# A change to a kernel

A Trainium2 kernel in raw Bass. Each change is traced through the code before it is run; then its result is given, and at the end why.

## The inputs

The reference program's inputs, by name, type and shape:

~~~text
x: float32 [8, 128, 128]
ctx_1024: float32 [8, 77, 128]
mask_1x1xSxS2_bk1: bool [1, 1, 128, 77]
L0_attn_ln_gamma: float32 [128]
L0_attn_ln_beta: float32 [128]
L0_attn_w_qkv: float32 [128, 384]
L0_attn_b_qkv: float32 [384]
L0_attn_w_out: float32 [128, 128]
L0_attn_b_out: float32 [128]
L0_xattn_Wq: float32 [128, 128]
L0_xattn_Wkv: float32 [128, 256]
L0_xattn_Wp: float32 [128, 128]
L0_xattn_bp: float32 [128]
L0_xattn_ln_g: float32 [8]
L0_xattn_ln_b: float32 [8]
L0_ffn_gate_w: float32 [8, 128]
L0_ffn_down_w: float32 [8, 64, 128]
L0_ffn_down_b: float32 [8, 64]
L0_ffn_up_w: float32 [8, 128, 64]
L0_ffn_up_b: float32 [8, 128]
L1_attn_ln_w: float32 [128]
L1_attn_ln_b: float32 [128]
L1_attn_r_w1: float32 [128, 64]
L1_attn_r_b1: float32 [64]
L1_attn_r_w2: float32 [64, 1]
L1_attn_r_b2: float32 [1]
L1_attn_Wq: float32 [128, 128]
L1_attn_bq: float32 [128]
L1_attn_Wk: float32 [128, 128]
L1_attn_bk: float32 [128]
L1_attn_Wv: float32 [128, 128]
L1_attn_bv: float32 [128]
L1_attn_Wo: float32 [128, 128]
L1_attn_bo: float32 [128]
L1_attn_in_w: float32 [128, 512]
L1_attn_conv_w: float32 [256, 4]
L1_attn_conv_b: float32 [256]
L1_attn_xproj_w: float32 [256, 40]
L1_attn_dt_w: float32 [8, 256]
L1_attn_dt_b: float32 [256]
L1_attn_A_log: float32 [256, 16]
L1_attn_Dp: float32 [256]
L1_attn_out_w: float32 [256, 128]
L1_xattn_W_q: float32 [128, 128]
L1_xattn_W_k: float32 [128, 128]
L1_xattn_W_v: float32 [128, 128]
L1_xattn_W_o: float32 [128, 128]
L1_ffn_gate_w: float32 [128, 8]
L1_ffn_Wg: float32 [8, 128, 256]
L1_ffn_Wu: float32 [8, 128, 256]
L1_ffn_Wd: float32 [8, 256, 128]
~~~

## The kernel

This version passes the check below. Parts that the changes do not touch are left out, as marked.

~~~python
from contextlib import ExitStack
import math
import numpy as np
import concourse.bass as bass
from concourse import mybir
F32 = mybir.dt.float32
BF16 = mybir.dt.bfloat16
U8 = mybir.dt.uint8
ALU = mybir.AluOpType
ACT = mybir.ActivationFunctionType
AX = mybir.AxisListType
B, T, D = 8, 128, 128
H, HD = 16, 8
G = 4
J = H // G
NU = B * G
NC = 77
VW = 32
HB = B // 2
E0, BN = 8, 64
KSEL = T // 4
TS = T - KSEL
DC, DS, DTR = 4, 16, 8
DIN = 2 * D
NH = DIN // 128
# ... lines 26 to 31 left out
class Ring:
    def __init__(self, banks, full, copied, jobs):
        self.banks, self.full, self.copied, self.jobs = banks, full, copied, jobs
        self.index = {name: n for n, name in enumerate(jobs)}
        self.filled = self.emptied = 0
    def fill(self, pe, name):
        n, size = self.filled, len(self.banks)
        assert self.jobs[n] == name, (self.jobs[n], name)
        if n >= size:
            pe.wait_ge(self.copied, n - size + 1)
        self.filled += 1
        return self.banks[n % size]
    def take(self, reader, name):
        n = self.emptied
        assert self.jobs[n] == name, (self.jobs[n], name)
        reader.wait_ge(self.full, n + 1)
        self.emptied += 1
        return self.banks[n % len(self.banks)]
    def wait_copied(self, eng, *names):
        eng.wait_ge(self.copied, max(self.index[n] for n in names) + 1)
    def drain(self, pe):
        if self.filled:
            pe.wait_ge(self.copied, self.filled)
# ... lines 55 to 67 left out
class Attention:
    def __init__(self, sem, name, nk, scale, kM, V, Wo, XB, Xout, masked=False):
        self.nk, self.scale, self.kM, self.V = nk, scale, kM, V
# ... lines 71 to 82 left out
        self.proj_ready = sem(f"{name}_proj_ready")
# ... lines 84 to 109 left out
            else:
                pe.wait_ge(self.max_ready if before == "max" else self.exp_ready, G * k + slot + 1)
# ... lines 112 to 121 stand in the diff
    with ctx:
        _build(nc, ctx, a, out)
def _build(nc, ctx, a, out):
# ... lines 125 to 128 left out
    PS = ctx.enter_context(nc.psum_tensor("PS", [128, 8, 512], F32))
    ident = sb("ident", [128, 128])
    identb = sb("identb", [128, 128], BF16)
    after = sb("after", [128, 128])
# ... lines 133 to 136 left out
    headmask = sb("headmask", [128, J])
    spread8 = sb("spread8", [E0, E0 * BN])
    BT = sb("BT", [128, NH * B * TS // 256, DS])
# ... lines 140 to 151 left out
    ctxN = sb("ctxN", [128, B, D])
    untransposed = sb("untransposed", [128, 12 * D])
    W5 = untransposed[:, 0:4 * D].rearrange("p (i n) -> p i n", i=4)
    W5T = sb("W5T", [128, 4, D])
# ... lines 156 to 171 left out
    X = [sb(f"X{i}", [128, B, D]) for i in range(2)]
# ... lines 173 to 175 left out
    ctxT = sb("ctxT", [128, B, NC])
    qT = sb("qT", [128, B, T])
    big = sb("big", [128, J * B * T + B * H * VW])
# ... lines 179 to 187 left out
    att = sb("att", [128, 2 * H * T])
# ... lines 189 to 192 left out
    R = sb("R", [128, B, D]); st = sb("st", [128, B, 6]); mv = sb("mv", [128, B, 2]); ve = sb("ve", [128, B]); rstd = sb("rstd", [128, B])
# ... lines 194 to 198 left out
    aring = Ring([0, 1, 2, 3], sem("act_bank_full"), sem("act_bank_copied"), ACT_JOBS)
    dring = Ring([4, 5, 6, 7], sem("dve_bank_full"), sem("dve_bank_copied"), DVE_JOBS)
# ... lines 201 to 203 left out
    def event(name):
        if name not in ev:
            ev[name] = sem(name)
        return ev[name]
    at1 = Attention(sem, "at1", T, 1 / math.sqrt(HD), kM1, V1, Wo1[:], XB, X[1])
    at2 = Attention(sem, "at2", NC, math.sqrt(HD), kM2, V2, Wp2[:], XB, X[0])
    at5 = Attention(sem, "at5", NC, 1 / math.sqrt(HD), kM5, V5, W5T[:, 3, :], X[0], X[1], masked=True)
# ... lines 211 to 215 left out
    def bank4(i, p=128):
        return PS[0:p, i, :].rearrange("p (b t) -> p b t", b=4)
# ... lines 218 to 267 left out
    W768 = B * TS
    du = untransposed[:].rearrange("p (h n) -> p h n", h=NH)
    xc = V2full[:, 0:NH * W768].rearrange("p (h n) -> p h n", h=NH)
    zs = V2full[:, NH * W768:2 * NH * W768].rearrange("p (h n) -> p h n", h=NH)
    delta = big[:, 0:2 * W768].rearrange("p (h n) -> p h n", h=NH)
    def spare(t):
        return t[:].rearrange("p b d -> p (b d)")[:, 0:W768]
    dA = [big[:, (2 + i) * W768:(3 + i) * W768] for i in range(2)] + [untransposed[:, 0:W768]]
    PSflat = PS[:].rearrange("p k n -> p (k n)")
    ypieces = [(0, 0, 512), (0, 512, 768), (1, 0, 256), (1, 256, 768)]
    dBu = [PSflat[:, (4 + 2 * i) * 512:(4 + 2 * i) * 512 + W768] for i in range(2)]
# ... lines 279 to 287 stand in the diff
    WvM = kM2flat[:, 256:256 + J * D].rearrange("p (j d) -> p j d", j=J)
    jmask = kM2flat[:, 768:768 + J * HD]
    Csb = [kM2flat[:, 2 * W768:3 * W768], spare(XH), spare(xT)]
    NCS = len(Csb)
    W384 = HB * TS
    sp_exp = big[:, 2 * W768:4 * W768].rearrange("p (h n) -> p h n", h=NH)
    sp_log = att[:, 2560:2560 + NH * W768].rearrange("p (h n) -> p h n", h=NH)
    XI = big[:, 4 * B * T:8 * B * T].rearrange("p (s b n) -> p b s n", s=2, b=B)
    zerob = sb("zerob", [128, 1], BF16)
    acc = untransposed[:].rearrange("p (h c n) -> p h c n", h=NH, c=2)
    chosenT = sb("chosenT", [128, B, KSEL])
    hrT = big[0:D // 2, 2 * B * T:3 * B * T].rearrange("p (b t) -> p b t", b=B)
    Srow = big[:, 0:B * T].rearrange("p (b t) -> p b t", b=B)
    scol = sb("scol", [128, B]); masks = V2full[:, 2 * NH * W768:2 * NH * W768 + B * T]
    lower = masks.bitcast(BF16)[:, 0:B * T].rearrange("p (b t) -> p b t", b=B); equal = masks.bitcast(BF16)[:, B * T:2 * B * T].rearrange("p (b t) -> p b t", b=B)
    sel = sb("sel", [128, B]); unsel = sb("unsel", [128, B]); cumU = sb("cumU", [128, B])
    pos = sb("pos", [128, B]); posa = sb("posa", [128, B])
    Perm = X[0]; PermT = masks.rearrange("p (b t) -> p b t", b=B)
# ... lines 306 to 312 stand in the diff
    Crows = att[DTR + DS:NPROJ, 0:W768]
    Cdram = nc.dram_tensor("Cdram", [DS, W768], F32, kind="Internal").ap()
# ... lines 315 to 327 left out
    def _(sp):
# ... lines 329 to 334 left out
        for s in range(DS):
            if s >= NCS:
                sp.wait_ge(event("hC_ready"), NH * (s - NCS + 1))
            sp.dma_start(Csb[s % NCS], Cdram[s:s + 1, :].to_broadcast([128, W768])).then_inc(event(f"C{s % NCS}_loaded"), 16)
# ... lines 339 to 348 left out
    def _(pool):
# ... lines 350 to 364 left out
        affine(ident[:], ALU.not_equal, [[-1, 128]]).then_inc(const_ready, 1)
# ... lines 366 to 405 left out
        def key_squares():
            dring.wait_copied(pool, "kv.3")
            P_.tensor_tensor(out=sq[0:NC], in0=qc[0:NC], in1=qc[0:NC], op=ALU.mult).then_inc(event("k_sq"), 1)
# ... lines 409 to 416 left out
        def residual1():
            loaded(pool, "x0", "x1", "a1")
            step(P_.tensor_tensor(out=XB[:], in0=X[0][:], in1=X[0][:], op=ALU.add))
            P_.tensor_tensor(out=XB[:], in0=XB[:], in1=wide(bo1), op=ALU.add).then_inc(at1.xb_ready, 1)
        def residual2():
            loaded(pool, "l2")
            P_.tensor_tensor(out=XB[:], in0=X[1][:], in1=wide(bp2), op=ALU.add).then_inc(at2.xb_ready, 1)
# ... lines 424 to 429 left out
        pool.wait_ge(aring.full, aring.index["k2.1"] + 1)
# ... lines 431 to 440 left out
        P_.memset(att[32:64, 0:W768], 1.0).then_inc(event("proj_ones"), 1)
# ... lines 442 to 471 left out
    def _(act):
        A_ = nc.scalar.activation
        def step(ins):
            act.wait_ge(act_step.sem, act_step.then(ins))
        def copy_out(name, dst, view, func=ACT.Identity, **kw):
            A_(dst, view(aring.take(act, name)), func, **kw).then_inc(aring.copied, 1)
        def masked(name, dst, view, scale, shift):
# ... lines 479 to 482 left out
            ins.then_inc(aring.copied, 1)
# ... lines 484 to 487 left out
        def half(t, c):
            return t[:, c * HB:(c + 1) * HB, :]
        def attention_scalar(at, between):
# ... lines 491 to 498 left out
            for i in range(-1, B + 4):
                if 0 <= i < B:
                    exponentials(i, (0, 1))
                if 0 <= i - 1 < B:
# ... lines 503 to 505 left out
                    A_(outT[:], bank4(at.out_bank(i - 1)), ACT.Copy).then_inc(at.outT_copied, 1)
                if i < B + 2:
                    lo, hi = (0 if i + 1 < B else T), (2 * T if i >= 2 else T)
                    act.wait_ge(at.flipped_ready, i + 2)
                    A_(flipped[:, i % 2, lo:hi], PS[:, at.bank("flip", i), lo:hi], ACT.Copy).then_inc(at.flipped_copied, 1)
# ... lines 511 to 545 left out
        A_(hr0[:], hss[:], ACT.Sqrt, scale=1.0 / HD, bias=eps_col[:]).then_inc(event("q_std"), 1)
# ... lines 547 to 557 left out
        dring.wait_copied(act, "logits8")
        A_(e8[:], g8[:], ACT.Exp).then_inc(event("gate3_exp"), 1)
# ... lines 560 to 563 left out
        for c in range(2):
            copy_out(f"xnT.{c}", half(xT, c), bank4, scale=lnwb4[:, 0:1], bias=lnwb4[:, 1:2])
        for c in range(2):
            copy_out(f"router.{c}", half(hrT, c), lambda i: bank4(i, D // 2), ACT.Gelu_apprx_tanh, bias=rb1[:])
        def token_in(b):
# ... lines 569 to 575 stand in the diff
            token_in(b)
        loaded(act, "ssm")
        def first_tap(n):
            c, h = n // NH, n % NH
# ... lines 580 to 610 stand in the diff
            act.wait_ge(act_step.sem, sized)
            A_(sp_exp[:, :, w], sp_exp[:, :, w], ACT.Exp, scale=-1.0).then_inc(event("sp_exp"), 1)
        negated_exp(0)
        act.wait_ge(event("small_attention"), 1)
        A_(Pa[:], Pa[:], ACT.Exp, scale=1 / math.sqrt(HD)).then_inc(event("sp_exp"), 1)
        negated_exp(1)
        for c in range(2):
            w = slice(c * W384, (c + 1) * W384)
            act.wait_ge(event("sp_exp"), 2 * c + 1)
            A_(sp_log[:, :, w], sp_exp[:, :, w], ACT.Ln, bias=1.0).then_inc(event("sp_log"), 1)
# ... lines 621 to 635 stand in the diff
                act.wait_ge(event("delta_ready"), 2)
            if n == 2:
                act.wait_ge(event("duT_ready"), 2)
            if n >= NDA:
                act.wait_ge(event("h_ready"), n - NDA + 1)
            A_(dA[n % NDA].rearrange("p (b t) -> p b t", b=B)[:, :, 1:TS],
# ... lines 642 to 659 stand in the diff
            if NH * s + 3 < NH * DS:
                decay(NH * s + 3)
            if s + 2 < DS:
# ... lines 663 to 677 stand in the diff
            copy_out(f"q5.{c}", half(qT, c), bank4)
        attention_scalar(at5, {B + 1: lambda: copy_out("x5T.0", half(xT, 0), bank4)})
        for k in range(E1 * NI * 2):
            if k == NI * 2:
                dring.wait_copied(act, "logits6")
                A_(aff[:], aff[:], ACT.Exp).then_inc(event("aff_exp"), 1)
# ... lines 684 to 686 left out
            A_(silu6[k % 4], PS[:, k % 2, :], ACT.Silu).then_inc(event("silu_ready"), 1)
    @block.vector
    def _(dve):
        V_ = nc.vector
        def step(ins):
            dve.wait_ge(dve_step.sem, dve_step.then(ins))
        def take(name):
            return dring.take(dve, name)
        def bank_full(i, p=128, n=512):
            return PS[0:p, i, 0:n]
        def half(t, c):
            return t[:, c * HB:(c + 1) * HB, :]
# ... lines 699 to 721 left out
        def head_sums(rows, squares, sums):
            dve.wait_ge(event(squares), 1)
            V_.tensor_reduce(hss[0:rows], sq[0:rows].rearrange("p b (h d) -> p (b h) d", d=HD), axis=AX.X,
                             op=ALU.add).then_inc(event(sums), 1)
            dve.wait_ge(event(sums), 1)
            V_.tensor_scalar(hvar[0:rows], hss[0:rows], 1.0 / HD, EPS, ALU.mult, ALU.add).then_inc(event(sums), 1)
# ... lines 728 to 733 left out
        def attention_vector(at, between):
# ... lines 735 to 750 left out
            for i in range(-2, B + 4):
                ahead, done, added, left = i + 2 < B, 0 <= i - 1 < B, 0 <= i - 3 < B, 0 <= i - 4 < B
                b, n, r = i - 4, i - 1, i - 3
                if added:
                    dve.wait_ge(at.proj_ready, r + 1)
# ... lines 756 to 792 left out
                if added:
# ... lines 794 to 796 left out
                    V_.tensor_scalar(ve[:, r:r + 1], mv[:, r, 1:2], EPS, None, ALU.add).then_inc(at.eps_ready, 1)
# ... lines 798 to 816 left out
        V_.tensor_scalar(mb1[:], headmask[:], bqk1[:, 1:2], None, ALU.mult).then_inc(event("small"), 1)
        for p in range(4):
            kv = PS[0:NC, take(f"kv.{p}"), :].rearrange("p (b n) -> p b n", b=2)
            V_.tensor_copy(qc[0:NC, 2 * p:2 * p + 2, :], kv[:, :, 0:D])
            V_.tensor_copy(V2[:, 2 * p:2 * p + 2, :, 0:HD], kv[:, :, D:2 * D].rearrange("p b (h d) -> p b h d", h=H))\
                .then_inc(dring.copied, 1)
        for c in range(2):
            if c:
# ... lines 825 to 828 left out
                ins.then_inc(dring.copied, 1)
            i = take(f"v1.{c}")
            V_.tensor_tensor(V1[:, c * HB:(c + 1) * HB, :, 0:HD],
                             bank4(i).rearrange("p b (h d) -> p b h d", h=H),
                             bv1[:].rearrange("p (o h d) -> p o h d", o=1, h=H).to_broadcast([128, HB, H, HD]),
                             ALU.add).then_inc(dring.copied, 1)
        def weights2():
# ... lines 836 to 842 left out
            V_.tensor_scalar(sh2[:], headmask[:], gb2[:, 1:2], None, ALU.mult).then_inc(event("small"), 1)
# ... lines 844 to 857 left out
        for c in range(2):
            V_.tensor_copy(half(qc, c), bank4(take(f"q2.{c}"))).then_inc(dring.copied, 1)
        dring.wait_copied(dve, "q2.1")
        dve.wait_ge(aring.full, aring.index["k2.1"] + 1)
# ... lines 862 to 875 left out
        V_.tensor_scalar(g8[:], PS[0:8, i, 0:8], m8[:], 1.0 / T, ALU.subtract, ALU.mult).then_inc(dring.copied, 1)
        dve.wait_ge(dring.copied, dring.emptied)
# ... lines 878 to 892 left out
        V_.tensor_copy(cexp[:], PS[:, take("cexp"), 0:4 * B].rearrange("p (t b) -> p t b", t=4)).then_inc(dring.copied, 1)
        V_.tensor_copy(cT[0:E0], PS[0:8, take("cT"), 0:8]).then_inc(dring.copied, 1)
        dve.wait_ge(dring.copied, dring.emptied)
        for c in range(2):
            for t in range(4):
                aring.wait_copied(dve, f"hid.{t}.{c}")
# ... lines 899 to 904 left out
        for c in range(2):
# ... lines 906 to 914 left out
            V_.scalar_tensor_tensor(ve4[:, h], ve[:, h], EPS, mv[:, h, 1], ALU.mult, ALU.add).then_inc(event("ve4_ready"), 1)
# ... lines 916 to 920 left out
        for c in range(2):
            dve.wait_ge(event("rstd4_ready"), 2 + c + 1)
# ... lines 923 to 938 stand in the diff
        V_.tensor_tensor(lower, Srow, wide(scol[:], [128, B, T]), ALU.is_lt)
        for b in range(B):
            V_.scalar_tensor_tensor(equal[:, b, :], Srow[:, b, :], scol[:, b:b + 1], after[:], ALU.is_equal, ALU.mult)\
                .then_inc(event("compared"), 1)
        i = take("rank")
        V_.tensor_scalar(unsel[:], PS[:, i, 0:B], float(KSEL), None, ALU.is_ge).then_inc(event("unsel"), 1)
        V_.tensor_scalar(sel[:], PS[:, i, 0:B], float(KSEL), None, ALU.is_lt).then_inc(dring.copied, 1)
        i = take("cumU")
        V_.tensor_copy(cumU[:], PS[:, i, 0:B])
        V_.tensor_scalar(posa[:], PS[:, i, 0:B], -2.0, slot_base[:], ALU.mult, ALU.add).then_inc(dring.copied, 1)
        dve.wait_ge(dring.copied, dring.emptied)
        step(V_.tensor_tensor(posa[:], posa[:], sel[:], ALU.mult))
        step(V_.tensor_tensor(pos[:], cumU[:], posa[:], ALU.add))
        for c in range(2):
            V_.tensor_tensor(half(Perm, c), colnum[:].rearrange("p (o t) -> p o t", o=1).to_broadcast([128, HB, T]),
                             wide(pos[:, c * HB:(c + 1) * HB], [128, HB, T]), ALU.is_equal).then_inc(event("perm"), 1)
        loaded(dve, "l4", "ssm")
# ... lines 956 to 984 stand in the diff
            step(V_.tensor_scalar(delta[:, :, w], sp_exp[:, :, w], 1.0, -1.0, ALU.add, ALU.add))
            step(V_.tensor_tensor(delta[:, :, w], sp_exp[:, :, w], delta[:, :, w], ALU.subtract))
            V_.scalar_tensor_tensor(delta[:, :, w], PS[:, 4 + 2 * c:6 + 2 * c, 0:W384], 0.0, delta[:, :, w], ALU.max, ALU.add)\
                .then_inc(event("relu_added"), 1)
        remainders(0)
        dve.wait_ge(event("turned"), 1)
        V_.tensor_copy(BT[:], PS[:, 0, 0:NK * NPROJ].rearrange("p (k n) -> p k n", k=NK)[:, :, DTR:DTR + DS])\
            .then_inc(event("BT_copied"), 1)
# ... lines 993 to 995 left out
        for c in range(2):
            w = slice(c * W384, (c + 1) * W384)
            dve.wait_ge(event("sp_log"), c + 1)
            dve.wait_ge(event("relu_added"), c + 1)
# ... lines 1000 to 1008 stand in the diff
            V_.memset(dA[i].rearrange("p (b t) -> p b t", b=B)[:, :, 0:1], 0.0)
        def scan(m):
            dve.wait_ge(event("dBu_ready"), m + 1)
            dve.wait_ge(event("dA_ready"), m + 1)
            if m >= NHS:
# ... lines 1014 to 1021 stand in the diff
            if n == 8:
                dve.wait_ge(event("oa_ready"), 1)
                V_.reciprocal(rsa[:, 0:128], sums[:, 0:128])
            if n == 10:
# ... lines 1026 to 1031 stand in the diff
        dve.wait_ge(event(f"C{(DS - 1) % NCS}_loaded"), 16 * ((DS - 1) // NCS + 1))
        dve.wait_ge(event("h_ready"), n + 1)
        dve.wait_ge(event("hC_used"), n - NHC + 1)
        V_.tensor_tensor(hC[n % NHC], hst[n % NHS], Csb[(DS - 1) % NCS], ALU.mult).then_inc(event("last_hC_ready"), 1)
        dve.wait_ge(event("z_gate"), 1)
        xc_flat, zs_flat = (t.rearrange("p h n -> p (h n)") for t in (xc, zs))
        for k in range(3):
            n = slice(512 * k, 512 * k + 512)
            dve.wait_ge(event("hC_used"), NH * (DS - 1) + (1 if k == 0 else NH))
            V_.tensor_tensor(xc_flat[:, n], PSflat[:, n], zs_flat[:, n], ALU.mult).then_inc(event("y_gated"), 1)
        loaded(dve, "bc4")
        for c in range(2):
            V_.tensor_tensor(dpos[TS:T, c * HB:(c + 1) * HB, :],
                             PS[TS:T, take(f"dposA.{c}"), :].rearrange("p (b n) -> p b n", b=HB),
                             posbias[TS:T, :].rearrange("p (o n) -> p o n", o=1).to_broadcast([KSEL, HB, D]),
                             ALU.add).then_inc(dring.copied, 1)
        for c in range(2):
            V_.tensor_copy(dpos[0:TS, c * HB:(c + 1) * HB, :],
                           PS[0:TS, take(f"dposS.{c}"), :].rearrange("p (b n) -> p b n", b=HB)).then_inc(dring.copied, 1)
        for c in range(2):
            i = take(f"dl.{c}")
            V_.scalar_tensor_tensor(half(R, c), half(X[1], c), 2.0, bank4(i), ALU.mult, ALU.add).then_inc(dring.copied, 1)
            dve.wait_ge(dring.copied, dring.emptied)
# ... lines 1055 to 1059 left out
        V_.tensor_copy(half(xT, 1), bank4(take("x5T.1"))).then_inc(dring.copied, 1)
        dve.wait_ge(at5.x_ready, B)
        for e in range(E1 + 1):
# ... lines 1063 to 1072 left out
            if e == 0:
# ... lines 1074 to 1076 left out
                V_.tensor_tensor(aff[:], lg, wide(am[:], [128, B, E1]), ALU.subtract).then_inc(dring.copied, 1)
                dve.wait_ge(dring.copied, dring.emptied)
# ... lines 1079 to 1082 left out
            if e >= 1:
                p = e - 1
                for c in range(2):
                    dve.wait_ge(event("down_ready"), 2 * p + c + 1)
                    for b4 in range(HB):
# ... lines 1088 to 1090 left out
                        V_.scalar_tensor_tensor(R[:, b, :], PS[:, 4 + (2 * p + c) % 4, b4 * D:(b4 + 1) * D],
                                                aff[:, b, p:p + 1], (R if p else X[1])[:, b, :],
                                                ALU.mult, ALU.add).then_inc(event("summed"), 1)
# ... lines 1094 to 1099 left out
    def _(pe):
        M_ = nc.tensor.matmul
        def fill(ring, name):
            return ring.fill(pe, name)
        def half(t, c):
            return t[:, c * HB:(c + 1) * HB, :]
        def flat(ap):
            return ap.rearrange("p b t -> p (b t)")
        def keep_busy(bank, n):
            for _ in range(n):
                M_(PS[:, bank, :], identb[:], negsel[:].rearrange("p j t -> p (j t)"), start=True, stop=True)
# ... lines 1111 to 1121 left out
        def row_products(ring, name, lhsTs, rhs, rows=128, width=D):
            i = fill(ring, name)
            for k, lhsT in enumerate(lhsTs):
                ins = M_(PS[0:rows, i, k * width:(k + 1) * width], lhsT, rhs, start=True, stop=True)
            ins.then_inc(ring.full, 1)
# ... lines 1127 to 1132 left out
        def attention_tensor(at, between, idle):
# ... lines 1134 to 1201 left out
            aring.drain(pe)
# ... lines 1203 to 1233 left out
        aring.wait_copied(pe, "ctxT.1")
# ... lines 1235 to 1241 left out
        for c in range(2):
            aring.wait_copied(pe, f"x0T.{c}")
# ... lines 1244 to 1258 left out
        for c in range(2):
            aring.wait_copied(pe, f"x1T.{c}")
# ... lines 1261 to 1268 left out
        def hidden(c, ts):
            aring.wait_copied(pe, f"x2T.{c}")
# ... lines 1271 to 1302 left out
        nc.tensor.transpose(PS[0:8, cT_bank, 0:8], c8[:], ident[0:8, 0:8]).then_inc(dring.full, 1)
        residual(1)
        hidden(1, (2, 3))
        dring.wait_copied(pe, "cT")
        for c in range(2):
# ... lines 1308 to 1310 left out
            for t in range(4):
                pe.wait_ge(event("hid_scaled"), 4 * c + t + 1)
                for b4 in range(HB):
                    b = c * HB + b4
                    ins = M_(PS[:, ups[c], b4 * D:(b4 + 1) * D], hid[:, t, b * T:(b + 1) * T], up3T[:, t, :],
                             start=False, stop=t == 3 and b4 == HB - 1)
            ins.then_inc(dring.full, 1)
        loaded(pe, "l5")
        transposes("W5T", [W5[:, k, :] for k in range(4)], 128, 128)
# ... lines 1320 to 1326 stand in the diff
        x_transposed("xnT", XH, event("xh4"), 1, idle=2)
# ... lines 1328 to 1334 stand in the diff
            aring.wait_copied(pe, f"router.{c}")
            product(aring, f"srow.{c}", rw2[:].to_broadcast([D // 2, 128]), half(hrT, c))
        token_in(0)
        aring.wait_copied(pe, "srow.1")
        i = fill(dring, "scol")
# ... lines 1340 to 1346 stand in the diff
            pe.wait_ge(event("compared"), b + 1)
            M_(PS[:, i, b:b + 1], lower[:, b, :], onesb[:], start=True, stop=False)
            ins = M_(PS[:, i, b:b + 1], equal[:, b, :], onesb[:], start=False, stop=True)
        ins.then_inc(dring.full, 1)
# ... lines 1351 to 1388 stand in the diff
        def delta_in(c):
            pe.wait_ge(event("proj_copied"), c + 1)
            for h in range(NH):
# ... lines 1392 to 1397 stand in the diff
                pe.wait_ge(event("sa_ready"), 1)
            for n in range(2):
                for c in range(4):
                    for a in range(2):
                        g = 2 * e + a
                        r = slice(32 * g, 32 * g + 32)
                        ins = M_(PS[32 * c:32 * c + 32, a, 256 * e + n * 128:256 * e + (n + 1) * 128].rearrange("p (j k) -> p j k", j=J),
# ... lines 1405 to 1417 stand in the diff
                pe.wait_ge(event("BT_copied"), 1)
            for k in range(4):
# ... lines 1420 to 1427 stand in the diff
                    M_(PS[32 * g:32 * g + 32, 3, b * KSEL:(b + 1) * KSEL], vaM[:, b, 32 * g:32 * g + 32],
                       PaT[:, pblock(g, n), 32 * c:32 * c + 32], start=True, stop=True)
            for g in range(G):
                ins = M_(PS[32 * g:32 * g + 32, 3, B * KSEL:2 * B * KSEL], jmask,
                         PaT[:, pblock(g, 0):pblock(g, 0) + 2, :].rearrange("p n k -> p (n k)"), start=True, stop=True)
            ins.then_inc(event("oa_ready"), 1)
        def z_in(n):
            h, c = n % NH, n // NH
            if n:
                pe.wait_ge(event("z_copied"), n)
            else:
                pe.wait_ge(event("oaT_ready"), 1)
            for b4 in range(HB):
                b = c * HB + b4
                ins = M_(PS[:, 3, b4 * TS:(b4 + 1) * TS], XI[:, b, 1, 128 * h:128 * h + 128], Perm[:, b, 0:TS],
                         start=True, stop=True)
            ins.then_inc(event("z_ready"), 1)
        def y_piece(h, lo, hi):
# ... lines 1446 to 1468 stand in the diff
            if n < NH * DS - 1:
                pe.wait_ge(event("hC_ready"), n + 1)
# ... lines 1471 to 1477 left out
        for c in range(2):
            pe.wait_ge(event("du_ready"), c + 1)
            for k in range(NK // 2):
                for h in range(NH):
                    to = (4 + 2 * c) * 512 + 256 * k + 128 * h
                    k6 = c * NK // 2 + k
                    ins = nc.tensor.transpose(PSflat[:, to:to + 128], du[:, h, 128 * k6:128 * (k6 + 1)], ident[:])
# ... lines 1485 to 1494 stand in the diff
            if n >= 17 and n % 2 and n < 25:
                z_in((n - 17) // 2)
            if n >= 3:
                accumulate(n - 3)
        for n in range(NH * DS - 3, NH * DS):
            accumulate(n)
        def perm_turned(c):
            for b4 in range(HB):
                ins = nc.tensor.transpose(PS[:, 3 + 4 * c, b4 * 128:(b4 + 1) * 128], Perm[:, c * HB + b4, :], ident[:])
            ins.then_inc(event("turned"), 1)
        pe.wait_ge(event("z_copied"), 2 * NH)
        perm_turned(0)
        pe.wait_ge(event("h_ready"), NH * DS)
        perm_turned(1)
        pe.wait_ge(event("oaT_ready"), 1)
        for c in range(2):
            i = fill(dring, f"dposA.{c}")
            for b4 in range(HB):
                ins = M_(PS[TS:T, i, b4 * D:(b4 + 1) * D], oaT[:, c, 32 * b4:32 * b4 + 32], Wqkvo4[:, 3, :],
                         start=True, stop=True)
            ins.then_inc(dring.full, 1)
# ... lines 1516 to 1522 stand in the diff
                for h in range(NH):
                    ins = M_(PS[0:TS, i, b4 * D:(b4 + 1) * D], xc[:, h, b * TS:(b + 1) * TS], outw4[:, h, :],
# ... lines 1525 to 1534 left out
        for c in range(2):
            aring.wait_copied(pe, f"x4T.{c}")
# ... lines 1537 to 1548 left out
        def first_expert():
            pe.wait_ge(experts_loaded, 3 * 16)
            aring.drain(pe)
# ... lines 1552 to 1602 left out
~~~

## The check

Each version is built for the chip and then run in the instruction-level simulator with its race detector on. The run must end, and the outputs must be finite and agree with the reference within bounds. A version can fail by a data race, a semaphore race, a deadlock, NaN or inf, wrong values, a read of memory that it has not written, or a refusal by the build. The simulator fills memory that was never written with NaN and refuses most reads of bytes that still belong to an earlier tile. The race detector takes semaphore waits and drains, with what follows from them, as order. Queue order serves between TensorE's matmuls and transposes, except in the row-tile case below; on another engine it does not order a compute instruction's write after an earlier compute instruction's read, whatever the distance. It also counts as data races, when nothing orders them, two engines on one PSUM bank and 32-partition quadrant, reads included; two matmuls from different row tiles of one tiling mode into one bank and quadrant; and two Pool instructions in which different Q7 cores both read or both write the same 16 partitions, the cores being counted from each operand's start partition. A wait on an engine's compute instruction covers its earlier compute instructions. Most reads of SBUF or PSUM bytes last written under another tensor's name are refused, padding included.

## Change 1, to the kernel above

~~~diff
--- before.py
+++ after.py
@@ -112,10 +112,10 @@
 ACT_JOBS = (["ctxT.0", "ctxT.1", "x0T.0", "x0T.1", "q1.0", "k1.0", "q1.1"]
             + ["x1T.0", "down3T", "up3T", "gate3T", "x1T.1", "k2.0", "k2.1", "q2T.0", "q2T.1"]
             + ["x2T.0"] + [f"hid.{t}.0" for t in range(4)] + ["x2T.1"] + [f"hid.{t}.1" for t in range(4)]
-            + ["W5T", "k5.0", "xnT.0", "xnT.1", "router.0", "router.1", "srow.0", "srow.1"] + [f"XI.{b}" for b in range(B)]
+            + ["W5T", "k5.0", "xnT.0", "xnT.1", "router.0", "router.1", "srow.0", "srow.1", "XI.0", "v5.1"] + [f"XI.{b}" for b in range(1, B)]
             + ["x4T.0", "x4T.1", "q5.0", "q5.1", "x5T.0"])
 DVE_JOBS = (["kv.0", "kv.1", "kv.2", "kv.3", "v1.0", "k1.1", "v1.1", "q2.0", "q2.1"]
-            + ["logits8", "cexp", "cT", "up.0", "up.1", "v5.0", "k5.1", "v5.1", "scol"]
+            + ["logits8", "cexp", "cT", "up.0", "up.1", "v5.0", "k5.1", "scol"]
             + ["rank", "cumU", "dposA.0", "dposA.1", "dposS.0", "dposS.1", "dl.0", "dl.1", "x5T.1", "logits6"])
 def build(nc, a, out):
     ctx = ExitStack()
@@ -279,9 +279,10 @@
     NK = W768 // 128
     duT = big[:, 4 * W768:6 * W768].rearrange("p (k d) -> p k d", k=NK)
     qTflat = qT[:].rearrange("p b t -> p (b t)")
-    diagB = [att[:, 1536:1536 + W768].rearrange("p (k t) -> p k t", k=NK), qTflat[:, 0:W768].rearrange("p (k t) -> p k t", k=NK)]
+    scaled = [[att[:, 1536 + 256 * k:1536 + 256 * (k + 1)] for k in range(NK)],
+              [qTflat[:, 256 * k:256 * (k + 1)] for k in range(4)] + [att[:, 3072 + 256 * k:3072 + 256 * (k + 1)] for k in range(2)]]
     hst = [big[:, (6 + i) * W768:(7 + i) * W768] for i in range(2)] + [untransposed[:, W768:2 * W768]]
-    hC = [att[:, 768:1536], att[:, 2304:3072], att[:, 3072:3840], spare(ctxN)]
+    hC = [att[:, 768:1536], R[:, 0:6, :].rearrange("p b d -> p (b d)"), Pa[:].rearrange("p n k -> p (n k)")[:, 0:W768], spare(ctxN)]
     NDA, NDB, NHS, NHC = len(dA), len(dBu), len(hst), len(hC)
     kM2flat = kM2[:].rearrange("p j b n -> p (j b n)")
     diagD = kM2flat[:, 0:NH * D].rearrange("p (h n) -> p h n", h=NH)
@@ -306,7 +307,7 @@
     qTa = ctxT[:].rearrange("p b t -> p (b t)")[:, 0:B * KSEL].rearrange("p (b k) -> p b k", b=B); kMa = att[:, 1536:1536 + J * B * KSEL].rearrange("p (j b k) -> p j b k", j=J, b=B)
     vaM, PaT = sq, XB
     mxa = sb("mxa", [128, 2 * H]); rsa = sb("rsa", [128, B * KSEL])
-    oaT = R[:, 4:6, :]
+    oaT = R[:, 6:8, :]
     def pblock(g, n):
         return 4 * (g % 2) + 2 * (g // 2) + n
     projsb = att[0:NPROJ + 1, 0:W768]
@@ -569,7 +570,9 @@
             copy_out(f"XI.{b}", XI[:, b], lambda i: PS[:, i, :].rearrange("p (s n) -> p s n", s=2), ACT.Copy)
         for c in range(2):
             copy_out(f"srow.{c}", half(Srow, c), bank4, bias=rb2[:])
-        for b in range(4):
+        token_in(0)
+        copy_out("v5.1", V5[:, HB:B, :, 0:HD], lambda i: bank4(i, NC).rearrange("p b (h d) -> p b h d", h=H), ACT.Copy)
+        for b in range(1, 4):
             token_in(b)
         table(ACT.Silu)
         for b in range(4, B):
@@ -580,31 +583,34 @@
             act.wait_ge(event("xi_ready"), n + 1)
             A_(acc[:, h, c, :], PS[:, 4 + n, 0:W384], ACT.Identity, scale=convw[:, h, DC - 1:DC], bias=convb[:, h:h + 1])\
                 .then_inc(event("tap"), 1)
-        first_tap(0)
-        first_tap(1)
+        def conv_silu(c, h):
+            act.wait_ge(event("conv"), 2 * (DC - 1) * c + ((DC - 1) * (h + 1) if c else NH * (DC - 2) + h + 1))
+            A_(xc[:, h, c * W384:(c + 1) * W384], acc[:, h, c, :], ACT.Silu).then_inc(event("xc_ready"), 1)
+        for n in range(3):
+            first_tap(n)
         act.wait_ge(event("chosen_ready"), 1)
         A_(chosenT[:].rearrange("p b k -> p (b k)"), PS[:, 0, 0:B * KSEL], ACT.Identity, scale=lnwb4[:, 0:1], bias=lnwb4[:, 1:2])\
             .then_inc(event("chosen_copied"), 1)
-        first_tap(2)
+        conv_silu(0, 0)
         first_tap(3)
-        def conv_silu(c):
-            for h in range(NH):
-                act.wait_ge(event("conv"), c * NH * (DC - 1) + NH * (DC - 2) + h + 1)
-                A_(xc[:, h, c * W384:(c + 1) * W384], acc[:, h, c, :], ACT.Silu).then_inc(event("xc_ready"), 1)
+        conv_silu(0, 1)
         act.wait_ge(event("chosen_ready"), 2)
         A_(qTa, PS[:, 1, 0:B * KSEL].rearrange("p (b k) -> p b k", b=B), ACT.Identity, bias=bqk4[:, 0:1])\
             .then_inc(event("chosen_copied"), 1)
-        conv_silu(0)
         act.wait_ge(event("small"), 3)
-        for j in range(J):
-            ins = A_(kMa[:, j, :, :], PS[:, 1, B * KSEL:2 * B * KSEL].rearrange("p (b k) -> p b k", b=B), ACT.Identity,
-                     scale=headmask[:, j:j + 1], bias=mb4[:, j:j + 1])
-        ins.then_inc(event("chosen_copied"), 1)
-        conv_silu(1)
+        def small_keys(j):
+            return A_(kMa[:, j, :, :], PS[:, 1, B * KSEL:2 * B * KSEL].rearrange("p (b k) -> p b k", b=B), ACT.Identity,
+                      scale=headmask[:, j:j + 1], bias=mb4[:, j:j + 1])
+        small_keys(0)
+        small_keys(1)
+        conv_silu(1, 0)
+        small_keys(2)
+        conv_silu(1, 1)
+        small_keys(3).then_inc(event("chosen_copied"), 1)
         table(ACT.Exp)
         def negated_exp(c):
             w = slice(c * W384, (c + 1) * W384)
-            act.wait_ge(event("proj_ready"), 3 * c + 3)
+            act.wait_ge(event("proj_ready"), 2 * c + 4)
             sized = act_step.then(A_(sp_exp[:, :, w], PS[:, 4 + 2 * c:6 + 2 * c, 0:W384], ACT.Abs))
             if c == 0:
                 A_(Aneg[:], Alog[:], ACT.Exp).then_inc(event("a_exp"), 1)
@@ -621,15 +627,7 @@
         for k in range(2):
             act.wait_ge(event("turned"), k + 2)
             A_(half(PaT, 1 - k), bank4(1 - k), ACT.Copy).then_inc(event("chosen_copied"), 1)
-        def values_copy(n):
-            act.wait_ge(event("chosen_ready"), 3)
-            A_(half(vaM, n), bank4(2 + n), ACT.Copy).then_inc(event("chosen_copied"), 1)
-        values_copy(0)
         table(ACT.Exp)
-        def z_copy(n):
-            h, c = n % NH, n // NH
-            act.wait_ge(event("z_ready"), n + 1)
-            A_(zs[:, h, c * W384:(c + 1) * W384], PS[:, 3, 0:W384], ACT.Copy).then_inc(event("z_copied"), 1)
         def decay(n):
             s, h = n // NH, n % NH
             if n < NH:
@@ -642,18 +640,25 @@
                delta[:, h, :].rearrange("p (b t) -> p b t", b=B)[:, :, 1:TS],
                ACT.Exp, scale=Aneg[:, h, s:s + 1]).then_inc(event("dA_ready"), 1)
         def scale(s):
-            if s == 1:
-                act.wait_ge(event("BT_copied"), 1)
             if s >= 2:
                 act.wait_ge(event("dBu_ready"), NH * (s - 1))
             for k in range(NK):
-                ins = A_(diagB[s % 2][:, k, :], ident[:], ACT.Identity, scale=BT[:, k, s:s + 1])
+                ins = A_(scaled[s % 2][k], duT[:, k, :], ACT.Identity, scale=BT[:, k, s:s + 1])
             ins.then_inc(event("scaled"), 1)
         act.wait_ge(event("duT_ready"), 1)
         A_(duT[:, 0:NK // 2, :], PSflat[:, 4 * 512:4 * 512 + W768].rearrange("p (k d) -> p k d", k=NK // 2), ACT.Identity)\
             .then_inc(event("duT0_copied"), 1)
+        act.wait_ge(event("duT0_copied"), 1)
+        act.wait_ge(event("BT_copied"), 1)
+        for k in range(NK):
+            if k == NK // 2:
+                act.wait_ge(event("duT_ready"), 2)
+            ins = A_(scaled[0][k], duT[:, k, :] if k < NK // 2 else PSflat[:, 6 * 512 + 256 * (k - NK // 2):6 * 512 + 256 * (k - NK // 2) + 256],
+                     ACT.Identity, scale=BT[:, k, 0:1])
+        ins.then_inc(event("scaled"), 1)
         decay(0)
         decay(1)
+        act.wait_ge(event("duT1_copied"), 1)
         scale(1)
         decay(2)
         for s in range(DS):
@@ -663,15 +668,11 @@
                 scale(s + 2)
             if NH * s + 4 < NH * DS:
                 decay(NH * s + 4)
-            if s == 0:
-                values_copy(1)
-            if 8 <= s < 12:
-                z_copy(s - 8)
         act.wait_ge(event("z_copied"), 2 * NH)
         A_(zs[:], zs[:], ACT.Silu).then_inc(event("z_gate"), 1)
         for c in range(2):
             act.wait_ge(event("turned"), c + 4)
-            A_(half(PermT, c), bank4(3 + 4 * c), ACT.Copy).then_inc(event("z_copied"), 1)
+            A_(half(PermT, c), bank4(3 + 4 * c), ACT.Copy).then_inc(event("chosen_copied"), 1)
         for c in range(2):
             copy_out(f"x4T.{c}", half(xT, c), bank4)
         for c in range(2):
@@ -923,16 +924,12 @@
             for b in range(c * HB, (c + 1) * HB):
                 ins = V_.tensor_scalar(X[1][:, b, :], summed(b), mv[:, b, 0:1], rstd[:, b:b + 1], ALU.subtract, ALU.mult)
             ins.then_inc(dring.copied, 1)
-        def values(c):
-            V_.tensor_copy(V5[:, c * HB:(c + 1) * HB, :, 0:HD],
-                           bank4(take(f"v5.{c}"), NC).rearrange("p b (h d) -> p b h d", h=H)).then_inc(dring.copied, 1)
-        values(0)
+        V_.tensor_copy(V5[:, 0:HB, :, 0:HD], bank4(take("v5.0"), NC).rearrange("p b (h d) -> p b h d", h=H)).then_inc(dring.copied, 1)
         i = take("k5.1")
         for j in range(J):
             ins = V_.tensor_scalar(kM5[:, j, HB:B, :], PS[:, i, 0:HB * NC].rearrange("p (b n) -> p b n", b=HB),
                                    headmask[:, j:j + 1], None, ALU.mult)
         ins.then_inc(dring.copied, 1)
-        values(1)
         aring.wait_copied(dve, "srow.1")
         V_.tensor_copy(scol[:], PS[:, take("scol"), 0:B]).then_inc(dring.copied, 1)
         dve.wait_ge(dring.copied, dring.emptied)
@@ -956,29 +953,30 @@
         V_.tensor_scalar(mb4[:], headmask[:], bqk4[:, 1:2], None, ALU.mult).then_inc(event("small"), 1)
         n = 0
         for c in range(2):
-            for j in range(DC - 2, -1, -1):
-                for h in range(NH):
-                    if j == DC - 2:
-                        dve.wait_ge(event("tap"), NH * c + h + 1)
-                    else:
-                        dve.wait_ge(event("conv"), n - NH + 1)
-                    late = DC - 1 - j
-                    a_ = acc[:, h, c, :].rearrange("p (b t) -> p b t", b=HB)[:, :, late:TS]
-                    x_ = PS[:, 4 + NH * c + h, 0:W384].rearrange("p (b t) -> p b t", b=HB)[:, :, 0:TS - late]
-                    V_.scalar_tensor_tensor(a_, x_, convw[:, h, j:j + 1], a_, ALU.mult, ALU.add).then_inc(event("conv"), 1)
-                    n += 1
+            taps = [(j, h) for j in range(DC - 2, -1, -1) for h in range(NH)] if c == 0 else \
+                [(j, h) for h in range(NH) for j in range(DC - 2, -1, -1)]
+            for j, h in taps:
+                if j == DC - 2:
+                    dve.wait_ge(event("tap"), NH * c + h + 1)
+                else:
+                    dve.wait_ge(event("conv"), n if c else n - NH + 1)
+                late = DC - 1 - j
+                a_ = acc[:, h, c, :].rearrange("p (b t) -> p b t", b=HB)[:, :, late:TS]
+                x_ = PS[:, 4 + NH * c + h, 0:W384].rearrange("p (b t) -> p b t", b=HB)[:, :, 0:TS - late]
+                V_.scalar_tensor_tensor(a_, x_, convw[:, h, j:j + 1], a_, ALU.mult, ALU.add).then_inc(event("conv"), 1)
+                n += 1
         dve.wait_ge(event("proj_ones"), 1)
         def projections(c):
-            dve.wait_ge(event("proj_ready"), 3 * c + 1)
+            dve.wait_ge(event("proj_ready"), c + 1)
             V_.tensor_copy(projsb[0:NPROJ, c * W384:(c + 1) * W384], PS[0:NPROJ, 4 + 2 * c, 0:W384]).then_inc(event("proj_copied"), 1)
         projections(0)
+        projections(1)
         dve.wait_ge(event("sa_ready"), 2)
         Sa = PS[:, 0:2, :].rearrange("p a (n k) -> p a n k", k=KSEL)
         step(V_.tensor_reduce(mxa[:].rearrange("p (a n) -> p a n", a=2), Sa, axis=AX.X, op=ALU.max))
         V_.tensor_tensor(Pa[:].rearrange("p (a n) k -> p a n k", a=2), Sa,
                          mxa[:].rearrange("p (a n o) -> p a n o", a=2, o=1).to_broadcast([128, 2, H, KSEL]), ALU.subtract)\
             .then_inc(event("small_attention"), 1)
-        projections(1)
         def remainders(c):
             w = slice(c * W384, (c + 1) * W384)
             dve.wait_ge(event("sp_exp"), 2 * c + 1)
@@ -1000,9 +998,9 @@
             V_.tensor_tensor(delta[:, :, w], sp_log[:, :, w], delta[:, :, w], ALU.add).then_inc(event("delta_ready"), 1)
             dve.wait_ge(event("delta_ready"), c + 1)
             V_.tensor_tensor(du[:, :, w], delta[:, :, w], xc[:, :, w], ALU.mult).then_inc(event("du_ready"), 1)
-        dve.wait_ge(event("BT_copied"), 1)
-        V_.tensor_tensor(diagB[0], ident[:].rearrange("p (o t) -> p o t", o=1).to_broadcast([128, NK, 128]),
-                         BT[:, :, 0:1].to_broadcast([128, NK, 128]), ALU.mult).then_inc(event("first_inputs"), 1)
+        dve.wait_ge(event("chosen_ready"), 3)
+        for n in range(2):
+            V_.tensor_copy(half(vaM, n), bank4(2 + n)).then_inc(event("small_attention"), 1)
         for i in range(NDA):
             if i == NDA - 1:
                 dve.wait_ge(event("duT_ready"), 2)
@@ -1014,8 +1012,9 @@
                 dve.wait_ge(event("hC_ready"), m - NHS + 1)
             V_.tensor_tensor_scan(hst[m % NHS], dA[m % NDA], dBu[m % NDB], 0.0, ALU.mult, ALU.add)\
                 .then_inc(event("h_ready"), 1)
+        dve.wait_ge(event("scaled"), 1)
         V_.tensor_copy(duT[:, NK // 2:NK, :], PSflat[:, 6 * 512:6 * 512 + W768].rearrange("p (k d) -> p k d", k=NK // 2))\
-            .then_inc(event("first_inputs"), 1)
+            .then_inc(event("duT1_copied"), 1)
         outs, sums = (PS[:, 3, k * B * KSEL:(k + 1) * B * KSEL] for k in range(2))
         for n in range(NH * DS):
             scan(n)
@@ -1026,6 +1025,11 @@
                 step(V_.reciprocal(rsa[:, 128:256], sums[:, 128:256]))
             if n == 12:
                 step(V_.tensor_tensor(rsa[:], outs, rsa[:], ALU.mult))
+            if 18 <= n < 26 and n % 2 == 0:
+                m = (n - 18) // 2
+                h, c = m % NH, m // NH
+                dve.wait_ge(event("z_ready"), m + 1)
+                V_.tensor_copy(zs[:, h, c * W384:(c + 1) * W384], PS[:, 3, 0:W384]).then_inc(event("z_copied"), 1)
             if n == 14:
                 V_.tensor_scalar(oaT.rearrange("p n d -> p (n d)"), rsa[:], bv4[:], None, ALU.add).then_inc(event("oaT_ready"), 1)
         n = NH * DS - 1
@@ -1320,7 +1324,7 @@
         aring.wait_copied(pe, "W5T")
         product(aring, "k5.0", W5T[:, 1, :], half(ctxT, 0), cols=HB * NC)
         def values(c):
-            row_products(dring, f"v5.{c}", [ctxT[:, b, :] for b in range(c * HB, (c + 1) * HB)], W5T[:, 2, :], NC)
+            row_products(aring if c else dring, f"v5.{c}", [ctxT[:, b, :] for b in range(c * HB, (c + 1) * HB)], W5T[:, 2, :], NC)
         values(0)
         product(dring, "k5.1", W5T[:, 1, :], half(ctxT, 1), cols=HB * NC)
         loaded(pe, "l4", "ssm")
@@ -1328,7 +1332,6 @@
         for c in range(2):
             aring.wait_copied(pe, f"xnT.{c}")
             product(aring, f"router.{c}", rw1[:], half(xT, c), rows=D // 2)
-        values(1)
         def token_in(b):
             product(aring, f"XI.{b}", xT[:, b, :], inw4[:])
         for c in range(2):
@@ -1340,7 +1343,8 @@
         for b in range(B):
             ins = nc.tensor.transpose(PS[:, i, b:b + 1], Srow[0:1, b, :], ident[0:1, 0:1])
         ins.then_inc(dring.full, 1)
-        for b in range(1, 5):
+        values(1)
+        for b in range(1, 4):
             token_in(b)
         i = fill(dring, "rank")
         for b in range(B):
@@ -1351,38 +1355,39 @@
         i = fill(dring, "cumU")
         pe.wait_ge(event("unsel"), 1)
         M_(PS[:, i, 0:B], after[:], unsel[:], start=True, stop=True).then_inc(dring.full, 1)
-        for b in range(5, B):
+        for b in range(4, B):
             token_in(b)
         dring.drain(pe)
-        def inner_inputs(c):
+        def inner_inputs(c, h):
             pe.wait_ge(event("perm"), c + 1)
             aring.wait_copied(pe, f"XI.{HB * c + HB - 1}")
-            for h in range(NH):
-                for b4 in range(HB):
-                    ins = M_(PS[:, 4 + NH * c + h, b4 * TS:(b4 + 1) * TS], XI[:, c * HB + b4, 0, 128 * h:128 * h + 128],
-                             Perm[:, c * HB + b4, 0:TS], start=True, stop=True)
-                ins.then_inc(event("xi_ready"), 1)
-        inner_inputs(0)
-        pe.wait_ge(event("perm"), 2)
+            for b4 in range(HB):
+                ins = M_(PS[:, 4 + NH * c + h, b4 * TS:(b4 + 1) * TS], XI[:, c * HB + b4, 0, 128 * h:128 * h + 128],
+                         Perm[:, c * HB + b4, 0:TS], start=True, stop=True)
+            ins.then_inc(event("xi_ready"), 1)
+        inner_inputs(0, 0)
+        inner_inputs(0, 1)
+        inner_inputs(1, 0)
         aring.drain(pe)
         for b in range(B):
             ins = M_(PS[:, 0, b * KSEL:(b + 1) * KSEL], XH[:, b, :], Perm[:, b, TS:T], start=True, stop=True)
         ins.then_inc(event("chosen_ready"), 1)
-        inner_inputs(1)
+        inner_inputs(1, 1)
         pe.wait_ge(event("chosen_copied"), 1)
         pe.wait_ge(event("prepared"), 2 + NH)
         for k in range(2):
             ins = M_(PS[:, 1, k * B * KSEL:(k + 1) * B * KSEL], Wqkvo4[:, k, :], chosenT[:].rearrange("p b k -> p (b k)"),
                      start=True, stop=True)
         ins.then_inc(event("chosen_ready"), 1)
-        for b in range(B):
-            for j in range(J):
-                ins = M_(PS[32 * j:32 * j + 32, 2 + b // HB, (b % HB) * D:(b % HB + 1) * D], chosenT[:, b, :], WvM[:, j, :],
-                         start=True, stop=True)
-        ins.then_inc(event("chosen_ready"), 1)
+        def chosen_values():
+            for b in range(B):
+                for j in range(J):
+                    ins = M_(PS[32 * j:32 * j + 32, 2 + b // HB, (b % HB) * D:(b % HB + 1) * D], chosenT[:, b, :], WvM[:, j, :],
+                             start=True, stop=True)
+            ins.then_inc(event("chosen_ready"), 1)
         def proj(c):
-            pe.wait_ge(event("xc_ready"), NH * (c + 1))
             for k in range(NH):
+                pe.wait_ge(event("xc_ready"), NH * c + k + 1)
                 ins = M_(PS[0:NPROJ, 4 + 2 * c, 0:W384], xproj[:, k, :], xc[:, k, c * W384:(c + 1) * W384],
                          start=(k == 0), stop=(k == NH - 1))
             ins.then_inc(event("proj_ready"), 1)
@@ -1392,6 +1397,7 @@
                 M_(PS[:, 4 + 2 * c + h, 0:W384], dtw[:, 128 * h:128 * h + 128], projsb[:, c * W384:(c + 1) * W384],
                    start=True, stop=True).then_inc(event("proj_ready"), 1)
         proj(0)
+        proj(1)
         pe.wait_ge(event("chosen_copied"), 3)
         for e in range(2):
             if e:
@@ -1405,13 +1411,13 @@
                                  qTa[r, 4 * n + c, :], kMa[r, :, 4 * n + c, :], start=True, stop=True)
             ins.then_inc(event("sa_ready"), 1)
         delta_in(0)
-        proj(1)
         delta_in(1)
         pe.wait_ge(event("small_attention"), 1)
         for k in range(NK):
             ins = nc.tensor.transpose(PS[:, 0, k * NPROJ:(k + 1) * NPROJ], projsb[0:NPROJ, 128 * k:128 * (k + 1)],
                                       ident[0:NPROJ, 0:NPROJ])
         ins.then_inc(event("turned"), 1)
+        chosen_values()
         pe.wait_ge(event("sp_exp"), 2)
         for m in (1, 0):
             if m == 0:
@@ -1420,8 +1426,10 @@
                 ins = nc.tensor.transpose(PS[:, m, 128 * k:128 * (k + 1)],
                                           Pa[:, 16 * m + 4 * k:16 * m + 4 * k + 4, :].rearrange("p j k -> p (j k)"), ident[:])
             ins.then_inc(event("turned"), 1)
+        pe.wait_ge(event("relu_added"), 1)
+        keep_busy(4, 14)
         def weighted_values():
-            pe.wait_ge(event("chosen_copied"), 7)
+            pe.wait_ge(event("small_attention"), 3)
             for b in range(B):
                 n, c = b // 4, b % 4
                 for g in range(G):
@@ -1446,23 +1454,23 @@
             return PSflat[:, h * W768 + lo:h * W768 + hi]
         def y_start(k):
             if k == 0:
-                pe.wait_ge(event("chosen_copied"), 6)
+                pe.wait_ge(event("chosen_copied"), 5)
                 M_(y_piece(0, 0, 512), diagD[:, 0, :], xc[:, 0, 0:512], start=True, stop=False)
             elif k == 1:
                 M_(PS[:, 1, :], identb[:], zerob[:].to_broadcast([128, 512]), start=True, stop=False)
                 M_(y_piece(0, 512, 768), diagD[:, 0, :], xc[:, 0, 512:768], start=False, stop=False)
                 M_(y_piece(1, 0, 256), diagD[:, 1, :], xc[:, 1, 0:256], start=False, stop=False)
             else:
+                pe.wait_ge(event("small_attention"), 2)
                 M_(y_piece(1, 256, 768), diagD[:, 1, :], xc[:, 1, 256:768], start=True, stop=False)
         def inputs(n):
             s, h = n // NH, n % NH
-            if s:
-                pe.wait_ge(event("scaled"), s)
+            pe.wait_ge(event("scaled"), s + 1)
             if n >= NDB:
                 pe.wait_ge(event("h_ready"), n - NDB + 1)
             for k in range(NK):
-                ins = M_(dBu[n % NDB][:, 128 * k:128 * (k + 1)], duT[:, k, 128 * h:128 * (h + 1)], diagB[s % 2][:, k, :],
-                         start=True, stop=True)
+                ins = nc.tensor.transpose(dBu[n % NDB][:, 128 * k:128 * (k + 1)],
+                                          scaled[s % 2][k][:, 128 * h:128 * (h + 1)], ident[:])
             ins.then_inc(event("dBu_ready"), 1)
         def accumulate(n):
             h = n % NH
@@ -1485,10 +1493,11 @@
             ins.then_inc(event("duT_ready"), 1)
             y_start(c)
         pe.wait_ge(event("duT0_copied"), 1)
-        pe.wait_ge(event("first_inputs"), 2)
         inputs(0)
         y_start(2)
         for n in range(1, NH * DS):
+            if n == 1:
+                pe.wait_ge(event("duT1_copied"), 1)
             inputs(n)
             if n == 4:
                 weighted_values()
@@ -1516,7 +1525,7 @@
         pe.wait_ge(event("y_gated"), 3)
         for c in range(2):
             if c:
-                pe.wait_ge(event("z_copied"), 2 * NH + 2)
+                pe.wait_ge(event("chosen_copied"), 7)
             i = fill(dring, f"dposS.{c}")
             for b4 in range(HB):
                 b = c * HB + b4
~~~

### Trace

1. Inventory, in diff order.
- Job lists: "v5.1" moves from DVE_JOBS to ACT_JOBS after "XI.0".
- `diagB` becomes `scaled` (att, qT); `hC[1]`, `hC[2]` move to R and Pa; `oaT` moves to R[:, 6:8].
- ACT: v5.1 copy, conv order, `negated_exp` count, no value or z copies, first scale split, PermT copies increment `chosen_copied`.
- DVE: v5.1 gone, per-h taps, both projections early, vaM copies on `small_attention`, `duT1_copied`, z copies.
- PE: values(1) moved, `inner_inputs` split, `chosen_values` later, keep_busy on bank 4, dBu by transposes, final wait on `chosen_copied` 7.

2. Ring order. PE fills srow, XI.0, scol (dring), v5.1, XI.1 and on; ACT takes srow.0, srow.1, XI.0, v5.1, XI.1. The asserts hold. v5.1 has act index 35 and bank 3; its fill waits for 32 copies, which includes XI-predecessors only, and ACT reaches them without needing v5.1. Closed.

3. Space aliases. W768 = 768. `scaled[0]` is att 1536..3072, over kMa (1536..2560) and `sp_log` (2560..4096). The k = 0..2 writes reach only 2304; they follow duT_ready 1, which PE gives after both sa groups. From k = 3 ACT waits duT_ready 2, hence du_ready 2, after the last `sp_log` read. `scaled[1]` adds att 3072..3584, later still. `hC[1]` is R 0:6 against `oaT` 6:8: disjoint. `hC[2]` over Pa is first used at n = 2, behind h_ready 3 through the scan, later than PE's Pa transposes. The Pool lines that write hC are left out.

4. Conv. For c = 0, increments 1..6 go h0,h1 per tap; `conv_silu(0,0)` waits 5, (0,1) waits 6. For c = 1, h0 gives 7,8,9 and h1 10,11,12; the waits are 9 and 12. For c = 1, each DVE tap after the first of its h waits `n`, its predecessor. proj(0) writes bank 4 after xc_ready 1, when conv 5 has ended all reads of bank 4; proj(1) writes bank 6 after xc_ready 3, that is conv 9. No stale accumulation there.

5. proj_ready: proj(0) 1, proj(1) 2, delta_in(0) 3 and 4, delta_in(1) 5 and 6. `projections(c)` waits 1, 2; `negated_exp(c)` waits 4, 6. Correct.

6. Does any banks 4..7 access collide around the first scale? ACT reads banks 6 and 7 (3072 + 256(k-3)) after duT_ready 2; DVE copies the same banks after `scaled` 1; PE's inputs(1) there waits duT1_copied. inputs(0) on banks 4, 5 waits duT0_copied and `scaled` 1. keep_busy on bank 4 waits relu_added 1, which follows ACT's Abs read too. Serial throughout. The transposes are fp32 into fp32 PSUM, legal. scale(s) waits dBu_ready 2(s-1), after PE's last read of slot s%2.

7. Values. `chosen_values` writes banks 2, 3; DVE copies them and raises `small_attention` to 2, 3. y_start(2) begins at flat 1024 = bank 2 after 2; weighted_values writes bank 3 after 3. `chosen_copied` now runs 1, 2, 3, PaT 4 and 5, PermT 6 and 7; y_start(0) waits 5 before banks 0, 1. Fits.

8. z: PE issues z_in at n = 17, 19, 21, 23; DVE copies at 18, 20, 22, 24. z_in(1) needs z_copied 1, given by DVE after scan(18), whose dBu PE has produced by then. No cycle. ACT then waits 4.

9. Does shortening DVE_JOBS shift banks late in the kernel? Indices: kv 0..3, v1.0 4, k1.1 5, v1.1 6, q2 7 and 8, logits8 9, cexp 10, cT 11, up 12 and 13, v5.0 14, k5.1 15, scol 16, rank 17, cumU 18, dposA.0 19, dposA.1 20, dposS.0 21, dposS.1 22. With `banks[n % size]` on [4, 5, 6, 7], dposA.0 gets 19 % 4 = 3, bank 7. Before the change it was index 20, bank 4, and dposS.1 (23) had bank 7.

10. Who else uses bank 7 then? `perm_turned(1)` transposes into `PS[:, 3 + 4 * c, ...]` = bank 7, and ACT reads it with `A_(half(PermT, c), bank4(3 + 4 * c), ACT.Copy)` after turned 5. That read completes at `chosen_copied` 7. The old bank-7 filler, dposS.1, sat behind the wait in `if c:`. Now dposA.0 is the filler.

11. What stands between perm_turned(1) and dposA.0 on PE? `pe.wait_ge(event("oaT_ready"), 1)`, met by DVE at n = 14, and fill's `pe.wait_ge(self.copied, n - size + 1)` = 16, met long before by k5.1's copy. Neither depends on ACT's PermT copy. The `chosen_copied` 7 wait comes later, before dposS.1. So `M_(PS[TS:T, i, ...])` writes bank 7, partitions 96..127, columns from 0, with nothing ordering it against ACT's read of all 128 partitions of that bank. PE issues it right behind the transposes, so ACT's copy is typically not even started.

12. Could another chain order them? ACT's PermT copies follow z_gate and turned; DVE's gating waits z_gate only, and PE waits y_gated after dposA. Nothing before dposA.0 carries the copy's completion. The Trainium skill's PSUM page also calls TensorE write against ScalarE read on one bank and quadrant a collision. Suspicion confirmed.

13. Other late shifts: dposA.1 bank 4, dposS.0 bank 5, dposS.1 bank 6, all free after h_ready 32. x4T.0 moves to act index 43, bank 3, after `chosen_copied` 7, so it is safe from PermT's first half.

14. Weighing: no deadlock found, and the counts agree. The unordered PE write and ACT read of bank 7 exist on every schedule. Corrupted PermT rows could also give wrong values, but the race detector should report first. The forecast is a data race at dposA.0.

Verdict before the run: it fails with a data race (chance of passing: 4 in 100).

### Result

The version failed with a data race.

~~~text
RaceCondition: Single-core race (core 0)
READ(big) without proper synchronization with prior op WRITE(big) which is DVE instruction #398, but this READ is only synchronized with DVE instructions through #395.
Prior Instruction I-2066 : DVE Memset out=[dt.float32@big_set+1536:[[8192, 128], [96, 8]]] mode=Const constant=0 
Current Instruction I-2074 : DVE TensorScalarPtr wait:S[dA_ready]>=1 out=[dt.float32@big_set+4608:[[8192, 128], [1, 768]]] in=[dt.float32@big_set+1536:[[8192, 128], [1, 768]], 0, dt.float32@PS_set+2048:[[4096, 128], [1, 768]]] op0=AluOpType.mult reverse0=False op1=AluOpType.add reverse1=False apply_transpose=False is_tensor_scalar_addr=False is_scalar_tensor_tensor=True is_tensor_tensor_scan=True negate_second_output=False  update:S[h_ready]++1
~~~

## Trying a fix

The message: `scan(0)` (I-2074) reads `dA[0]`, `big` from 1536, whose first columns DVE's Memset (I-2066, its instruction #398) wrote; the scan is ordered only through #395. Recounted, #396 and #397 are the two `vaM` copies, so #395 is the last `du` product. `dA_ready` 1 never covered the memsets. Formerly `inputs(0)` waited `first_inputs` 2, raised after them. The change replaced it by `duT1_copied`, which PE awaits only at n == 1; scans 1 and 2 remain covered. Scan 0 needs DVE's own completion wait; `step` supplies it without holding `inputs(0)` or adding a semaphore. Steps 9 to 11 also hold: `dposA.0` moved to bank 7, beside the `PermT` read. Bank 6 for that half puts `dposS.1`, behind its `chosen_copied` wait, there again.

~~~diff
--- before.py
+++ after.py
@@ -673,5 +673,5 @@
         for c in range(2):
             act.wait_ge(event("turned"), c + 4)
-            A_(half(PermT, c), bank4(3 + 4 * c), ACT.Copy).then_inc(event("chosen_copied"), 1)
+            A_(half(PermT, c), bank4(3 + 3 * c), ACT.Copy).then_inc(event("chosen_copied"), 1)
         for c in range(2):
             copy_out(f"x4T.{c}", half(xT, c), bank4)
@@ -1005,5 +1005,5 @@
             if i == NDA - 1:
                 dve.wait_ge(event("duT_ready"), 2)
-            V_.memset(dA[i].rearrange("p (b t) -> p b t", b=B)[:, :, 0:1], 0.0)
+            step(V_.memset(dA[i].rearrange("p (b t) -> p b t", b=B)[:, :, 0:1], 0.0))
         def scan(m):
             dve.wait_ge(event("dBu_ready"), m + 1)
@@ -1510,5 +1510,5 @@
         def perm_turned(c):
             for b4 in range(HB):
-                ins = nc.tensor.transpose(PS[:, 3 + 4 * c, b4 * 128:(b4 + 1) * 128], Perm[:, c * HB + b4, :], ident[:])
+                ins = nc.tensor.transpose(PS[:, 3 + 3 * c, b4 * 128:(b4 + 1) * 128], Perm[:, c * HB + b4, :], ident[:])
             ins.then_inc(event("turned"), 1)
         pe.wait_ge(event("z_copied"), 2 * NH)
~~~

Each memset is now complete before DVE reaches any scan, so `scan(0)` is ordered after `dA[0]`'s zeros. The step waits only on DVE itself and adds no cycle. Bank 6 is free for the second `PermT` half, since PE waits `h_ready` 32 first; `dposA.0`, `dposA.1` and `dposS.0` take banks 7, 4 and 5, and `dposS.1` takes bank 6 after `chosen_copied` 7. The remaining risk is a hidden race in left-out lines, around the moved `hC` buffers or `V5`. Chance of passing: 82 in 100.

The patched version passed the check.

The pass confirms that DVE's own wait orders `scan(0)` after the first memset; it was not run on a chip. For that pair the `step` hunk only quiets the check, by the Vector page's measurement given below. One wait after the memsets would do for the three steps, or a DVE wait for `duT1_copied` before the first scan. No run tested the bank 6 hunks alone, so they are not proven.

## Why change 1 failed

The rule comes from the message and the check: DVE's queue order does not count as order between this write and this read, while a wait does. Before the change the cover came through PE, whose wait let `dBu_ready` 1 carry the memsets to the scan.

On a chip (not run), the Vector page says one intervening DVE op removes the measured stale read. Two memsets and the duT copy intervene, so this pair troubles only the checker.

The trace in hindsight. The outcome was reached by another cause: the message names `dA[0]`, not bank 7.
- Step 14, "the race detector should report first. The forecast is a data race at dposA.0": the first report is the scan against the memset.
- Step 12, "DVE's gating waits z_gate only": it also waits on `hC_used`; the conclusion stands.
- Omission: step 1 never lists the removed `first_inputs` wait, so scan 0's cover was not traced.

The bank 7 fault of steps 9 to 12 recounts correctly. No run shows it alone, and the patched version lacks it. By the PSUM page that pair could harm a chip.

To carry over. When a change deletes or splits an event that another engine waited on, list every earlier access of the raising engine that its increment carried, small memsets included, and find a wait, or another order that still holds, covering each before the first access that conflicts with it.
